# A change to a kernel

A Trainium2 kernel in raw Bass. Each change is traced through the code before it is run; then its result is given, and at the end why.

## The inputs

From the reference program:

~~~python
kernel_name = 'mk_prb_d1_jaxref_r8_709e4a'
_drawn_inputs = setup_inputs
def setup_inputs(seed: int=0):
    np.random.seed(seed)
    _w = jnp.asarray
    def _L0_attn_setup():
        import jax, jax.numpy as jnp
        import numpy as np
        B, S, D = (4, 256, 256)
        H, HD = (16, 128)
        key = jax.random.key(seed)
        ks = jax.random.split(key, 5)
        sd = 1.0 / np.sqrt(D)
        return {'hidden_states': jax.random.normal(ks[0], (B, S, D), dtype=jnp.float32), 'Wq': jax.random.uniform(ks[1], (D, H * HD), jnp.float32, -sd, sd), 'Wk': jax.random.uniform(ks[2], (D, H * HD), jnp.float32, -sd, sd), 'Wv': jax.random.uniform(ks[3], (D, H * HD), jnp.float32, -sd, sd), 'Wo': jax.random.uniform(ks[4], (H * HD, D), jnp.float32, -sd, sd)}
    _L0_attn_in = _L0_attn_setup()
    def _L0_ffn_setup():
        import jax, jax.numpy as jnp
        import numpy as np
        HID = 256
        INTER = 1024
        NEXP = 8
        TOPK = 2
        EPS = 1e-05
        def _mock_fused_moe(x, selected_experts, routing_weights, expert_weight):
            y = jnp.einsum('bsh,hd->bsd', x, expert_weight)
            scale = routing_weights.sum(axis=-1, keepdims=True)
            return y * scale
        key = jax.random.key(seed)
        ks = jax.random.split(key, 6)
        s = lambda fan_in: 1.0 / np.sqrt(fan_in)
        return {'hidden_states': jax.random.normal(ks[0], (4, 512, HID), dtype=jnp.float32), 'gate_w': jax.random.uniform(ks[1], (HID, NEXP), jnp.float32, -s(HID), s(HID)), 'up_w': jax.random.uniform(ks[2], (HID, INTER), jnp.float32, -s(HID), s(HID)), 'down_w': jax.random.uniform(ks[3], (INTER, HID), jnp.float32, -s(INTER), s(INTER)), 'expert_weight': jax.random.normal(ks[4], (HID, HID), dtype=jnp.float32), 'ln_gamma': jnp.ones((HID,), jnp.float32), 'ln_beta': jnp.zeros((HID,), jnp.float32)}
    _L0_ffn_in = _L0_ffn_setup()
    _d = {'L0_attn_hidden_states': _L0_attn_in['hidden_states'], 'L0_attn_Wq': _L0_attn_in['Wq'], 'L0_attn_Wk': _L0_attn_in['Wk'], 'L0_attn_Wv': _L0_attn_in['Wv'], 'L0_attn_Wo': _L0_attn_in['Wo'], 'L0_ffn_gate_w': _L0_ffn_in['gate_w'], 'L0_ffn_up_w': _L0_ffn_in['up_w'], 'L0_ffn_down_w': _L0_ffn_in['down_w'], 'L0_ffn_expert_weight': _L0_ffn_in['expert_weight'], 'L0_ffn_ln_gamma': _L0_ffn_in['ln_gamma'], 'L0_ffn_ln_beta': _L0_ffn_in['ln_beta']}
    _x0 = _d['L0_attn_hidden_states']
    _d['L0_attn_hidden_states'] = jax.random.normal(jax.random.fold_in(jax.random.key(seed), 1), (4, 1024, 256), dtype=_x0.dtype)
    del _x0
    return _d
def setup_inputs(seed=0):
    import zlib
    import numpy as np
    out = dict(_drawn_inputs(seed))
    spreads = {'L0_ffn_ln_gamma': (1.0, 0.2), 'L0_ffn_ln_beta': (0.0, 0.1)}
    factors = {}
    for name, (base, spread) in spreads.items():
        noise = np.random.default_rng([zlib.crc32(name.encode()), seed]).standard_normal(out[name].shape)
        drawn = base * np.exp(spread * noise) if base else spread * noise
        out[name] = jnp.asarray(drawn.astype(out[name].dtype))
    for name, factor in factors.items():
        out[name] = (out[name] * factor).astype(out[name].dtype)
    return out
~~~

## The kernel

This version passes the check below. Parts that the changes do not touch are left out, as marked.

~~~python
from contextlib import ExitStack
import concourse.bass as bass
from concourse import mybir
F32 = mybir.dt.float32
F32R = mybir.dt.float32r
BF16 = mybir.dt.bfloat16
I32 = mybir.dt.int32
ALU = mybir.AluOpType
ACT = mybir.ActivationFunctionType
AX = mybir.AxisListType
P = 128
EPS = 1e-5
MASKED = -1e30
RSQRT_GUESS = float(0x5F3759DF)
NEWTON = 3
TILES = 16
SLOTS = 24
UNITS = 12
HALVES = 4
WO_UNITS = 8
PARTS = 4
SLOT_BEGIN = [0, 4, 12, 16, 24]
PART_QK0, PART_QK1, PART_V, PART_O = range(4)
PROJ_BANK, SPARE0, SPARE1 = range(3)
def step_order(last):
    scores = {0: [4], 1: [5], 2: [6, 7], 4: [8], 5: [9], 6: [10], 8: [11],
              12: [12], 13: [13], 14: [14, 15], 16: [16], 17: [17], 18: [18], 19: [19]}
    weights = {0: PART_QK0, 3: PART_O, 6: PART_QK1, 9: PART_V}
    units = {3: [("proj", 0, PROJ_BANK), ("proj", 1, SPARE0)], 4: [("proj", 2, SPARE1)],
             7: [("wo", 0, PROJ_BANK)], 9: [("wo", 1, SPARE0)], 10: [("proj", 3, SPARE1)],
             13: [("wo", 2, PROJ_BANK)], 14: [("wo", 3, PROJ_BANK)],
# ... lines 32 to 37 stand in the diff
        now = [q for q in scores.get(s, []) if not (last and q >= TILES)]
        order += [("scores", q, None) for q in now]
        order += [u for u in units.get(s, []) if not (last and u[0] == "proj")]
        if first:
            order.append(("turn", s + 1, None))
        if s + 2 not in SLOT_BEGIN and s + 1 < SLOTS:
            order.append(("turn", s + 1 if end else s + 2, None))
        order += [("exp", q, None) for q in now]
        if s in weights and not (last and weights[s] != PART_O):
            order.append(("weights", weights[s], None))
        order.append(("pv", s, None))
        if end:
# ... lines 50 to 56 stand in the diff
    B, S, D = x.shape
    HEADS_D = wq.shape[1]
    INTER = up_w.shape[1]
    EXPERTS = gate_w.shape[1]
    KT = D // P
    NT = S // P
    CH = 512
    NC = S // CH
    TPC = CH // P
    IT = INTER // P
    PAIRS = HEADS_D // (2 * P)
    SCALE = float(P) ** -0.5
    GW = D + EXPERTS
    assert (D, S, KT, NT, NC, IT) == (256, 1024, 2, 8, 2, 8)
    x_v = x.rearrange("b (t p) d -> b p t d", p=P)
# ... lines 72 to 75 left out
    wo_v = wo.rearrange("(g s p) n -> g p s n", p=P, s=2)
    with ExitStack() as ctx:
        def sb(name, shape, dt=F32):
            return ctx.enter_context(nc.sbuf_tensor(name, shape, dt))
# ... lines 80 to 83 left out
        xT_hi, xT_lo = (sb(f"xT_{h}", [P, KT, S], F32R) for h in ("hi", "lo"))
        shared = sb("shared", [P, 16384], F32R)
        qk_hi = shared[:, 0:4096].rearrange("p (h m s) -> p h m s", h=2, m=2)
        qk_lo = shared[:, 4096:8192].rearrange("p (h m s) -> p h m s", h=2, m=2)
        v_hi = shared[:, 8192:10240].rearrange("p (t h c) -> p t h c", t=NT, h=2)
        v_lo = shared[:, 10240:12288].rearrange("p (t h c) -> p t h c", t=NT, h=2)
        oT_hi = shared[:, 12288:14336].rearrange("p (h s) -> p h s", h=2)
        oT_lo = shared[:, 14336:16384].rearrange("p (h s) -> p h s", h=2)
        hid_hi = [shared[:, 8192 * c:8192 * c + 4096].rearrange("p (i s) -> p i s", i=IT) for c in range(NC)]
        hid_lo = [shared[:, 8192 * c + 4096:8192 * c + 8192].rearrange("p (i s) -> p i s", i=IT) for c in range(NC)]
        prob = [sb("prob0", [P, TPC, CH]), sb("prob1", [P, TPC, S])]
        xn = prob[0][:, :, :].rearrange("p r (a d) -> p (r a) d", a=2)
        hid = prob[1][:, :, :].rearrange("p r (a s) -> p (r a) s", a=2)
        pT_hi, pT_lo = (sb(f"pT_{h}", [P, 3, CH], F32R) for h in ("hi", "lo"))
        pD_hi, pD_lo = (sb(f"pD_{h}", [P, 2 * P], F32R) for h in ("hi", "lo"))
        w_raw = sb("w_raw", [P, PARTS, 512])
        w_hi, w_lo = (sb(f"w_{h}", [P, PARTS, 512], F32R) for h in ("hi", "lo"))
        up_hi, up_lo = (sb(f"up_{h}", [P, KT, INTER], F32R) for h in ("hi", "lo"))
        down_hi, down_lo = (sb(f"down_{h}", [P, IT, D], F32R) for h in ("hi", "lo"))
        eg_hi, eg_lo = (sb(f"eg_{h}", [P, KT, GW], F32R) for h in ("hi", "lo"))
        up_raw = prob[1][:, 0:2, :]
        down_raw = prob[1][:, 2:4, :].rearrange("p r (a n) -> p (r a) n", n=D)
        acc = sb("acc", [P, NT, D])
        eg_raw = acc[:, :, :].rearrange("p t d -> p (t d)")[:, 0:KT * GW].rearrange("p (k n) -> p k n", k=KT)
        xin = sb("xin", [P, NT, D])
        y = sb("y", [P, NT, D])
        gamma_b, beta_b = sb("gamma_b", [P, D]), sb("beta_b", [P, D])
        ident = sb("ident", [P, P])
# ... lines 112 to 117 stand in the diff
        ps_scores = [bank("ps_scores0", 2), bank("ps_scores1", 2)]
        ps_turn = [bank("ps_turn0"), bank("ps_turn1")]
        ps_out, ps_proj = bank("ps_out"), bank("ps_proj")
        banks = [ps_scores[0][:, 0:512], ps_scores[0][:, 512:1024], ps_scores[1][:, 0:512],
                 ps_scores[1][:, 512:1024], ps_turn[0][:, :], ps_turn[1][:, :], ps_out[:, :], ps_proj[:, :]]
        unit_banks = [banks[7], banks[1], banks[3]]
        s_const = sem("constants_made")
        s_fraw = sem("ffn_weights_loaded")
        s_fhi, s_flo = sem("ffn_weights_hi"), sem("ffn_weights_lo")
        s_xin = sem("x_loaded")
        s_raw = [sem(f"weights_loaded{p}") for p in range(PARTS)]
        s_whi, s_wlo = ([sem(f"weights_{h}{p}") for p in range(PARTS)] for h in ("hi", "lo"))
        s_dve = sem("vector_chain")
        s_xn, s_xt, s_xthi, s_xtlo = sem("xn_made"), sem("xT_made"), sem("xT_hi_made"), sem("xT_lo_made")
        s_up, s_relu, s_hid, s_hhi, s_hlo = sem("up_done"), sem("relu_made"), sem("hid_made"), sem("hid_hi_made"), sem("hid_lo_made")
        s_dn, s_y, s_yn = sem("down_done"), sem("y_made"), sem("y_normed")
        s_pool, s_fin = sem("pool_chain"), sem("ffn_added")
        s_proj, s_projhi, s_projlo = sem("proj_done"), sem("proj_hi_made"), sem("proj_lo_made")
        s_sc, s_max, s_exp, s_rcp = (sem(n) for n in ("scores_done", "max_made", "exp_made", "rcp_made"))
# ... lines 137 to 143 stand in the diff
        def slot_of(s):
            h = max(i for i in range(HALVES) if SLOT_BEGIN[i] <= s)
            j, kt = h % 2, s - SLOT_BEGIN[h]
            return h, j, h // 2, kt, max(0, kt - 4 * j)
        def proj_out(u):
            if u < 8:
                h, m, c = u // 4, (u % 4) // 2, u % 2
                return qk_hi[:, h, m, c * CH:(c + 1) * CH], qk_lo[:, h, m, c * CH:(c + 1) * CH], m == 0
            t = 2 * (u - 8)
            flat = "p t h c -> p (t h c)"
            return v_hi[:, t:t + 2].rearrange(flat), v_lo[:, t:t + 2].rearrange(flat), False
        def wo_tiles(i):
            t = 4 * (i // 2 % 2) + 2 * (i % 2)
            return t, t + 1
        def turned(s):
            _, _, _, _, r = slot_of(s)
            if r == TPC - 1:
                return pD_hi[:, P:2 * P], pD_lo[:, P:2 * P], r * P
            return pT_hi[:, s % 3, r * P:CH], pT_lo[:, s % 3, r * P:CH], r * P
# ... lines 163 to 168 stand in the diff
            with nc.allow_non_contiguous_dma(reason="rows of 8 gate weights"):
                sp.dma_start(eg_raw[:, :, D:GW], gate_w.rearrange("(k p) n -> p k n", p=P)).then_inc(s_out, 16)
# ... lines 171 to 178 stand in the diff
                        raw = w_raw[:, part, :].rearrange("p (m k c) -> p m k c", m=2, k=KT)
                        sp.wait_ge(s_wlo[part], n + 1)
                        sp.dma_start(raw[:, 0], wq_v[g, h]).then_inc(s_raw[part], 16)
                        sp.dma_start(raw[:, 1], wk_v[g, h]).then_inc(s_raw[part], 16)
                    sp.wait_ge(s_wlo[PART_V], n + 1)
# ... lines 184 to 194 stand in the diff
            pool.affine_select(out=ident[:, :], in_=ident[:, :], compare_op=ALU.not_equal, fill=1.0, base=0,
                               pattern=[[-1, P]], channel_multiplier=1).then_inc(s_pool, 1)
            pool.affine_select(out=mask_bf[:, :], in_=mask_bf[:, :], compare_op=ALU.is_ge, fill=MASKED, base=0,
                               pattern=[[-1, P]], channel_multiplier=1).then_inc(s_const, 1)
            pool.wait_ge(s_pool, 3)
            pool.tensor_copy(ident_bf[:, :], ident[:, :]).then_inc(s_const, 1)
# ... lines 201 to 206 stand in the diff
                    split_lo(b * PAIRS, part)
                for t in range(NT):
                    pool.wait_ge(s_yn, b * NT + t + 1)
                    pool.tensor_tensor(y[:, t, :], y[:, t, :], gamma_b[:, :], ALU.mult).then_inc(s_pool, 1)
                    pool.wait_ge(s_pool, b * 2 * NT + 2 * t + 4)
                    pool.tensor_tensor(y[:, t, :], y[:, t, :], beta_b[:, :], ALU.add).then_inc(s_pool, 1)
# ... lines 213 to 218 stand in the diff
                    split_lo(n + 1, PART_QK0)
                    split_lo(n, PART_O)
                    split_lo(n + 1, PART_QK1)
                    split_lo(n + 1, PART_V)
                split_lo(b * PAIRS + PAIRS - 1, PART_O)
        @block.tensor
        def _(pe):
            def three(ps, w_parts, m_parts, first, final):
                for i, (a, c) in enumerate(((0, 1), (1, 0), (0, 0))):
                    mm = pe.matmul(ps, w_parts[a], m_parts[c], start=first and i == 0, stop=final and i == 2)
                return mm
            def xT(k, lo, n):
                return xT_hi[:, k, lo:lo + n], xT_lo[:, k, lo:lo + n]
            def proj_products(ps, u):
                if u < 8:
                    h, m, c = u // 4, (u % 4) // 2, u % 2
                    part = (PART_QK0, PART_QK1)[h]
                    for k in range(KT):
                        at = (m * KT + k) * P
                        mm = three(ps, (w_hi[:, part, at:at + P], w_lo[:, part, at:at + P]), xT(k, c * CH, CH), k == 0, k == KT - 1)
                else:
                    for a in range(2):
                        for k in range(KT):
                            w = slice(k * 2 * P, (k + 1) * 2 * P)
                            mm = three(ps[:, a * 256:(a + 1) * 256], xT(k, (2 * (u - 8) + a) * P, P),
                                       (w_hi[:, PART_V, w], w_lo[:, PART_V, w]), k == 0, k == KT - 1)
                mm.then_inc(s_proj, 1)
            def scores(q):
                _, j, h, _, i = tile_of(q)
                width = (i + 1) * P
                ps = ps_scores[q % 2]
                qs = slice(i * P, (i + 1) * P)
                for c in range(j + 1):
                    w = min(CH, max(width - c * CH, 2 * P))
# ... lines 253 to 259 stand in the diff
                        if i == 8:
                            pe.wait_ge(s_projlo, n * UNITS + 8)
                        if i == 16:
                            pe.wait_ge(s_projlo, n * UNITS + UNITS + 4)
                        pe.wait_ge(s_exp, n * TILES + i - 1)
                        if tile_of(i)[1] == 1:
                            pe.wait_ge(*free[1 + i % 2])
                            free[1 + i % 2] = (s_exp, n * TILES + i + 1)
# ... lines 268 to 273 stand in the diff
                            pe.wait_ge(s_ptlo, n * SLOTS + i - 1)
                        for r in range(r0, TPC):
                            mm = pe.transpose(ps_turn[i % 2][:, r * P:(r + 1) * P], prob[j][:, r, kt * P:(kt + 1) * P], ident[:, :])
                        mm.then_inc(s_pt, 1)
                    elif kind == "pv":
                        h, j, hd, kt, r0 = slot_of(i)
                        if i == 0:
                            pe.wait_ge(s_projlo, n * UNITS + UNITS)
                        if kt == 0:
                            pe.wait_ge(s_otlo, n * HALVES + h + 1)
                        pe.wait_ge(s_ptlo, n * SLOTS + i + 1)
                        if r0 == TPC - 1:
                            m, cols = (pD_hi[:, :], pD_lo[:, :]), slice(CH - 2 * P, CH)
                        else:
                            m, cols = (pT_hi[:, i % 3, r0 * P:CH], pT_lo[:, i % 3, r0 * P:CH]), slice(r0 * P, CH)
                        three(ps_out[:, cols], (v_hi[:, kt, hd, :], v_lo[:, kt, hd, :]), m, kt == 0,
                              kt == 4 * j + 3).then_inc(s_pv, 1)
                    elif kind == "proj":
                        pe.wait_ge(*free[where])
                        if i in (0, 4, 8):
                            pe.wait_ge(s_wlo[(PART_QK0, PART_QK1, PART_V)[i // 4]], n + 3)
                        proj_products(unit_banks[where], i)
                        free[where] = (s_projlo, n * UNITS + UNITS + i + 1)
                    elif kind == "wo":
                        h, w = i // 4, slice(i // 4 * D, (i // 4 + 1) * D)
                        pe.wait_ge(*free[where])
                        if i == 0:
                            pe.wait_ge(s_wlo[PART_O], n + 2)
                        pe.wait_ge(s_otlo, n * HALVES + i // 2 + 2)
                        for a, t in enumerate(wo_tiles(i)):
                            mm = three(unit_banks[where][:, a * D:(a + 1) * D], (oT_hi[:, h, t * P:(t + 1) * P], oT_lo[:, h, t * P:(t + 1) * P]),
# ... lines 305 to 322 stand in the diff
                        pe.wait_ge(s_xtlo, b * 4 + 2 * (c + 1))
                    if e >= 4:
                        pe.wait_ge(s_relu, b * 16 + e - 3)
                    for k in range(KT):
                        w = slice(i * P, (i + 1) * P)
                        mm = three(banks[e % 4], (up_hi[:, k, w], up_lo[:, k, w]), xT(k, c * CH, CH), k == 0, k == KT - 1)
                    mm.then_inc(s_up, 1)
                for t in range(NT):
                    c = t // TPC
# ... lines 332 to 337 stand in the diff
                        three(banks[2 + t % 2][:, 0:GW], xT(k, t * P, P), (eg_hi[:, k, :], eg_lo[:, k, :]), k == 0, k == KT - 1)
                    if t % TPC == 0:
                        pe.wait_ge(s_hlo, b * 16 + 8 * (c + 1))
                    for i in range(IT):
# ... lines 342 to 354 stand in the diff
                            pe.wait_ge(s_y, b * NT + NT)
                            pe.wait_ge(s_projlo, n0 * UNITS + 4)
                        if i >= 2:
                            pe.wait_ge(s_exp, n0 * TILES + i - 1)
                        scores(i)
# ... lines 360 to 370 stand in the diff
                return act.activation(dst, src, ACT.Copy, scale=scale)
            def weights_hi(n, part):
                act.wait_ge(s_raw[part], n * (32 if part <= PART_QK1 else 16) + (32 if part <= PART_QK1 else 16))
                hi(w_hi[:, part, :], w_raw[:, part, :]).then_inc(s_whi[part], 1)
            def proj_hi(ps, n, u):
                dst, _, is_q = proj_out(u)
                act.wait_ge(s_proj, n * UNITS + u + 1)
                hi(dst, ps, SCALE if is_q else 1.0).then_inc(s_projhi, 1)
            def exp(n, q):
                _, j, _, r, i = tile_of(q)
                w = (i + 1) * P
# ... lines 382 to 388 stand in the diff
                    elif kind == "turn":
                        dst, _, at = turned(i)
                        act.wait_ge(s_pt, n * SLOTS + i + 1)
                        hi(dst, ps_turn[i % 2][:, at:CH]).then_inc(s_pthi, 1)
                    elif kind == "out":
                        act.wait_ge(s_pv, n * SLOTS + SLOT_BEGIN[i + 1])
                        hi(oT_hi[:, i // 2, (i % 2) * CH:(i % 2 + 1) * CH], ps_out[:, :]).then_inc(s_othi, 1)
                    elif kind == "weights":
                        if i == PART_O:
                            act.wait_ge(s_acc, n * WO_UNITS + 1)
# ... lines 399 to 416 stand in the diff
                for e in range(NC * IT):
                    if e >= IT:
                        act.wait_ge(s_hlo, b * 16 + e - IT + 1)
                    act.wait_ge(s_up, b * 16 + e + 1)
                    act.activation(hid[:, e % IT, :], banks[e % 4], ACT.Relu).then_inc(s_relu, 1)
                    if e > 0:
# ... lines 423 to 437 stand in the diff
        @block.vector
        def _(dve):
            def proj_lo(ps, n, u):
                h_, l_, is_q = proj_out(u)
                dve.wait_ge(s_projhi, n * UNITS + u + 1)
                if is_q:
                    ins = dve.scalar_tensor_tensor(out=l_, in0=ps, scalar=SCALE, in1=h_, op0=ALU.mult, op1=ALU.subtract)
                else:
                    ins = dve.tensor_tensor(l_, ps, h_, ALU.subtract)
                ins.then_inc(s_projlo, 1)
            def maximum(n, q):
                _, _, _, _, i = tile_of(q)
# ... lines 450 to 456 stand in the diff
                    elif kind == "turn":
                        h_, l_, at = turned(i)
                        dve.wait_ge(s_pthi, n * SLOTS + i + 1)
                        dve.tensor_tensor(l_, ps_turn[i % 2][:, at:CH], h_, ALU.subtract).then_inc(s_ptlo, 1)
                    elif kind == "out":
                        cols = slice((i % 2) * CH, (i % 2 + 1) * CH)
                        dve.wait_ge(s_othi, n * HALVES + i + 1)
                        dve.tensor_tensor(oT_lo[:, i // 2, cols], ps_out[:, :], oT_hi[:, i // 2, cols], ALU.subtract).then_inc(s_otlo, 1)
                        four = slice(4 * i, 4 * i + 4)
                        dve.reciprocal(prob_rcp[:, four], prob_sum[:, four]).then_inc(s_rcp, 1)
                    elif kind == "proj":
                        proj_lo(unit_banks[where], n + 1, i)
                    elif kind == "wo":
                        dve.wait_ge(s_rcp, n * HALVES + i // 2 + 1)
                        dve.wait_ge(s_acc, n * WO_UNITS + (1 if i < 4 else i - 2))
                        dve.wait_ge(s_wo, n * WO_UNITS + i + 1)
                        for a, t in enumerate(wo_tiles(i)):
                            q = 4 * (i // 2) + t % 4
# ... lines 475 to 538 stand in the diff
                                      ALU.subtract).then_inc(s_hlo, 1)
                for e in range(NC * IT):
                    dve.wait_ge(s_relu, b * 16 + e + 1)
                    r = hid[:, e % IT, :]
                    dve.tensor_tensor(r, r, r, ALU.mult).then_inc(s_hid, 1)
                    if e > 0:
                        hidden_lo(e - 1)
                hidden_lo(NC * IT - 1)
                for t in range(NT):
# ... lines 548 to 566 stand in the diff
    import numpy as _np
    import concourse.bacc as _bacc
    from concourse import mybir as _mybir
    from concourse.bass_utils import run_bass_kernel_spmd as _run
    nc = _bacc.Bacc("TRN2", target_bir_lowering=False, num_devices=1)
    arrays, args = {}, []
    for name in _INS:
        a = _np.ascontiguousarray(inputs[name])
        arrays[f"in_{name}_dram"] = a
        args.append(nc.dram_tensor(f"in_{name}_dram", a.shape, _mybir.dt.from_np(a.dtype), kind="ExternalInput").ap())
    shape = inputs[_INS[0]].shape
    out = nc.dram_tensor("out_0_dram", shape, _mybir.dt.float32, kind="ExternalOutput").ap()
# ... lines 579 to 581 left out
~~~

## The check

Each version is built for the chip and then run in the instruction-level simulator with its race detector on. The run must end, and the outputs must be finite and agree with the reference within bounds. A version can fail by a data race, a semaphore race, a deadlock, NaN or inf, wrong values, a read of memory that it has not written, or a refusal by the build. The simulator fills memory that was never written with NaN and refuses most reads of bytes that still belong to an earlier tile.

## Change 1, to the kernel above

~~~diff
--- before.py
+++ after.py
@@ -32,6 +32,11 @@
              15: [("proj", 4, PROJ_BANK), ("proj", 5, SPARE0)], 16: [("proj", 6, SPARE1)],
              18: [("wo", 4, PROJ_BANK)], 20: [("wo", 5, SPARE0)],
              21: [("proj", 7, SPARE1)], 22: [("proj", 8, PROJ_BANK)], 23: [("proj", 9, SPARE1)]}
+    if last:
+        norms = {14: [("moments", 0, None)], 16: [("normed", 0, None)], 17: [("normed", 1, None)],
+                 18: [("xturn", 0, SPARE1)], 19: [("xturn", 1, SPARE0)], 21: [("xturn", 2, SPARE1)],
+                 22: [("xturn", 3, PROJ_BANK)]}
+        units = {s: units.get(s, []) + norms.get(s, []) for s in range(SLOTS)}
     order = [("turn", 0, None)]
     for s in range(SLOTS):
         first, end = s in SLOT_BEGIN, s + 1 in SLOT_BEGIN
@@ -50,7 +55,7 @@
             order.append(("out", SLOT_BEGIN.index(s + 1) - 1, None))
     if not last:
         order += [("proj", 10, PROJ_BANK), ("proj", 11, SPARE0)]
-    return order + [("wo", 6, SPARE1), ("wo", 7, PROJ_BANK)]
+    return order + [("wo", 6, SPARE1 if not last else SPARE0), ("wo", 7, PROJ_BANK)]
 FIRST_ORDER = [("scores", 0), ("exp", 0), ("proj", 8), ("scores", 1), ("exp", 1), ("proj", 9),
                ("scores", 2), ("exp", 2), ("proj", 10), ("scores", 3), ("exp", 3), ("proj", 11)]
 def layer_kernel(nc, x, wq, wk, wv, wo, gate_w, up_w, down_w, expert_w, gamma, beta, out):
@@ -112,6 +117,7 @@
         ident_bf, mask_bf = sb("ident_bf", [P, P], BF16), sb("mask_bf", [P, P], BF16)
         stats = sb("stats", [P, NT, 6])
         mean, var, rstd, tmp, half = (sb(n, [P, NT]) for n in ("mean", "var", "rstd", "tmp", "half"))
+        mean_x, rstd_x = sb("mean_x", [P, NT]), sb("rstd_x", [P, NT])
         top8 = sb("top8", [P, NT, 8])
         top2 = sb("top2", [P, NT])
         neg_max, prob_sum, prob_rcp = (sb(n, [P, TILES]) for n in ("neg_max", "prob_sum", "prob_rcp"))
@@ -137,7 +143,8 @@
         s_pt, s_pthi, s_ptlo, s_pv = sem("turned"), sem("pT_hi_made"), sem("pT_lo_made"), sem("pv_done")
         s_othi, s_otlo = sem("oT_hi_made"), sem("oT_lo_made")
         s_wo, s_acc, s_out = sem("wo_done"), sem("acc_added"), sem("acc_loaded_or_stored")
-        CHAIN = 3 * (8 + 4 * NEWTON) + 2 * NT
+        MOMENTS = 8 + 3 * NEWTON
+        CHAIN = 3 * MOMENTS + 2 * NT
         def tile_of(q):
             h = q // 4
             return h, h % 2, (h // 2) % 2, q % 4, 4 * (h % 2) + q % 4
@@ -163,6 +170,7 @@
         block = ctx.enter_context(nc.Block())
         @block.sync
         def _(sp):
+            sp.dma_start(xin[:, :, :], x_v[0]).then_inc(s_xin, 16)
             sp.dma_start(up_raw, up_w.rearrange("(k p) n -> p k n", p=P)).then_inc(s_fraw, 16)
             sp.dma_start(down_raw, down_w.rearrange("(k p) n -> p k n", p=P)).then_inc(s_fraw, 16)
             sp.dma_start(eg_raw[:, :, 0:D], expert_w.rearrange("(k p) n -> p k n", p=P)).then_inc(s_out, 16)
@@ -171,8 +179,6 @@
             sp.dma_start(gamma_b[:, :], gamma.rearrange("(a d) -> a d", a=1).broadcast_to([P, D])).then_inc(s_fraw, 16)
             sp.dma_start(beta_b[:, :], beta.rearrange("(a d) -> a d", a=1).broadcast_to([P, D])).then_inc(s_fraw, 16)
             with sp.Fori(0, B) as b:
-                sp.wait_ge(s_fin, b * NT + 1)
-                sp.dma_start(xin[:, :, :], x_v[b]).then_inc(s_xin, 16)
                 with sp.Fori(0, PAIRS) as g:
                     n = b * PAIRS + g
                     for h, part in ((0, PART_QK0), (1, PART_QK1)):
@@ -184,11 +190,12 @@
                     sp.dma_start(w_raw[:, PART_V, :].rearrange("p (k c) -> p k c", k=KT), wv_v[g]).then_inc(s_raw[PART_V], 16)
                     sp.wait_ge(s_wlo[PART_O], n + 1)
                     sp.dma_start(w_raw[:, PART_O, :].rearrange("p (s c) -> p s c", s=2), wo_v[g]).then_inc(s_raw[PART_O], 16)
+                sp.wait_ge(s_fin, b * NT + NT)
+                sp.dma_start(xin[:, :, :], x_v[(b + 1) % B]).then_inc(s_xin, 16)
         @block.gpsimd
         def _(pool):
             for part in range(PARTS):
                 pool.memset(w_raw[:, part, 0:1], 0.0).then_inc(s_wlo[part], 1)
-            pool.memset(xin[:, 0, 0:1], 0.0).then_inc(s_fin, 1)
             pool.memset(ident[:, :], 0.0).then_inc(s_pool, 1)
             pool.memset(mask_bf[:, :], 0.0).then_inc(s_pool, 1)
             pool.wait_ge(s_pool, 2)
@@ -201,6 +208,9 @@
             def split_lo(n, part):
                 pool.wait_ge(s_whi[part], n + 1)
                 pool.tensor_tensor(w_lo[:, part, :], w_raw[:, part, :], w_hi[:, part, :], ALU.subtract).then_inc(s_wlo[part], 1)
+            for i, (raw, h_, l_) in enumerate(((up_raw, up_hi, up_lo), (down_raw, down_hi, down_lo), (eg_raw, eg_hi, eg_lo))):
+                pool.wait_ge(s_fhi, i + 1)
+                pool.tensor_tensor(l_[:, :, :], raw, h_[:, :, :], ALU.subtract).then_inc(s_flo, 1)
             pool.wait_ge(s_fraw, 64)
             with pool.Fori(0, B) as b:
                 for part in (PART_QK0, PART_QK1, PART_V):
@@ -213,6 +223,7 @@
                     pool.wait_ge(s_pool, b * 2 * NT + 2 * t + 5)
                     if t == 0:
                         pool.wait_ge(s_out, b * 16 + 32)
+                        pool.wait_ge(s_flo, 3)
                     pool.tensor_tensor(acc[:, t, :], y[:, t, :], xin[:, t, :], ALU.add).then_inc(s_fin, 1)
                 with pool.Fori(0, PAIRS - 1) as g:
                     n = b * PAIRS + g
@@ -253,7 +264,7 @@
                     ks = slice(c * CH, c * CH + w)
                     three(ps[:, ks], (qk_hi[:, h, 0, qs], qk_lo[:, h, 0, qs]), (qk_hi[:, h, 1, ks], qk_lo[:, h, 1, ks]), True, c < j)
                 pe.matmul(ps[:, qs], ident_bf[:, :], mask_bf[:, :], start=False, stop=True).then_inc(s_sc, 1)
-            def step(n, last):
+            def step(b, n, last):
                 free = [(s_acc, n * WO_UNITS + 1), (s_projlo, n * UNITS + UNITS), (s_acc, n * WO_UNITS + 1)]
                 for kind, i, where in step_order(last):
                     if kind == "scores":
@@ -268,6 +279,8 @@
                         scores(i)
                     elif kind == "turn":
                         h, j, _, kt, r0 = slot_of(i)
+                        if i == 0:
+                            pe.wait_ge(s_projlo, n * UNITS + 10)
                         if kt == 0:
                             pe.wait_ge(s_exp, n * TILES + 4 * (h + 1))
                         if i >= 2:
@@ -305,18 +318,22 @@
                                        (w_hi[:, PART_O, w], w_lo[:, PART_O, w]), True, True)
                         mm.then_inc(s_wo, 1)
                         free[where] = (s_acc, n * WO_UNITS + i + 2)
+                    elif kind == "xturn":
+                        pe.wait_ge(*free[where])
+                        x_transposed(unit_banks[where], b + 1, i)
+                        free[where] = (s_xtlo, b * 4 + 4 + i + 1)
+            def x_transposed(ps, b, g):
+                pe.wait_ge(s_xn, b * NT + TPC * (g // 2 + 1))
+                for r in range(TPC):
+                    mm = pe.transpose(ps[:, r * P:(r + 1) * P], xn[:, TPC * (g // 2) + r, (g % 2) * P:(g % 2 + 1) * P], ident[:, :])
+                mm.then_inc(s_xt, 1)
             pe.wait_ge(s_const, 2)
+            for g in range(4):
+                x_transposed(banks[4 + g], 0, g)
             with pe.Fori(0, B) as b:
                 n0 = b * PAIRS
                 pe.wait_ge(s_acc, n0 * WO_UNITS + 1)
-                for c in range(NC):
-                    pe.wait_ge(s_xn, b * NT + TPC * (c + 1))
-                    for k in range(KT):
-                        for r in range(TPC):
-                            mm = pe.transpose(banks[4 + 2 * c + k][:, r * P:(r + 1) * P],
-                                              xn[:, TPC * c + r, k * P:(k + 1) * P], ident[:, :])
-                        mm.then_inc(s_xt, 1)
-                pe.wait_ge(s_flo, 3)
+                pe.wait_ge(s_flo, 1)
                 for e in range(NC * IT):
                     c, i = e // IT, e % IT
                     if i == 0:
@@ -332,6 +349,7 @@
                     toks = slice((t % TPC) * P, (t % TPC + 1) * P)
                     if t == 0:
                         pe.wait_ge(s_relu, b * 16 + 16)
+                        pe.wait_ge(s_flo, 3)
                     if t >= 2:
                         pe.wait_ge(s_y, b * NT + t - 1)
                     for k in range(KT):
@@ -342,13 +360,12 @@
                         mm = three(banks[t % 2][:, 0:D], (hid_hi[c][:, i, toks], hid_lo[c][:, i, toks]),
                                    (down_hi[:, i, :], down_lo[:, i, :]), i == 0, i == IT - 1)
                     mm.then_inc(s_dn, 1)
-                    if t >= TPC:
-                        for u in (2 * (t - TPC), 2 * (t - TPC) + 1):
-                            if u in (0, 4):
-                                pe.wait_ge(s_wlo[u // 4], n0 + 2)
-                            if u >= 2:
-                                pe.wait_ge(s_projlo, n0 * UNITS + u - 1)
-                            proj_products(banks[7 - u % 2], u)
+                for u in range(8):
+                    if u in (0, 4):
+                        pe.wait_ge(s_wlo[u // 4], n0 + 2)
+                    if u >= 4:
+                        pe.wait_ge(s_projlo, n0 * UNITS + u - 3)
+                    proj_products(banks[4 + u % 4], u)
                 for kind, i in FIRST_ORDER:
                     if kind == "scores":
                         if i == 0:
@@ -360,11 +377,11 @@
                     elif kind == "proj":
                         if i == 8:
                             pe.wait_ge(s_wlo[PART_V], n0 + 2)
-                        pe.wait_ge(s_projlo, n0 * UNITS + i - 1)
-                        proj_products(banks[7 - i % 2], i)
+                        pe.wait_ge(s_projlo, n0 * UNITS + i - 3)
+                        proj_products(banks[4 + i % 4], i)
                 with pe.Fori(0, PAIRS - 1) as g:
-                    step(b * PAIRS + g, False)
-                step(b * PAIRS + PAIRS - 1, True)
+                    step(b, b * PAIRS + g, False)
+                step(b, b * PAIRS + PAIRS - 1, True)
         @block.scalar
         def _(act):
             def hi(dst, src, scale=1.0):
@@ -382,7 +399,7 @@
                 act.wait_ge(s_max, n * TILES + q + 1)
                 act.activation(prob[j][:, r, 0:w], ps_scores[q % 2][:, 0:w], ACT.Exp, bias=neg_max[:, q % TILES:q % TILES + 1],
                                accum_out=prob_sum[:, q % TILES:q % TILES + 1]).then_inc(s_exp, 1)
-            def step(n, last):
+            def step(b, n, last):
                 for kind, i, where in step_order(last):
                     if kind == "exp":
                         exp(n, i)
@@ -399,18 +416,23 @@
                         weights_hi(n if i == PART_O else n + 1, i)
                     elif kind == "proj":
                         proj_hi(unit_banks[where], n + 1, i)
+                    elif kind == "xturn":
+                        x_hi(unit_banks[where], b + 1, i)
+            def x_hi(ps, b, g):
+                act.wait_ge(s_xt, b * 4 + g + 1)
+                hi(xT_hi[:, g % 2, (g // 2) * CH:(g // 2 + 1) * CH], ps).then_inc(s_xthi, 1)
             act.wait_ge(s_fraw, 64)
             act.wait_ge(s_out, 32)
             hi(up_hi[:, :, :], up_raw).then_inc(s_fhi, 1)
             hi(down_hi[:, :, :], down_raw).then_inc(s_fhi, 1)
             hi(eg_hi[:, :, :], eg_raw).then_inc(s_fhi, 1)
+            for g in range(4):
+                x_hi(banks[4 + g], 0, g)
+            act.wait_ge(s_flo, 3)
             with act.Fori(0, B) as b:
                 n0 = b * PAIRS
                 for part in (PART_QK0, PART_QK1, PART_V):
                     weights_hi(n0, part)
-                for g in range(4):
-                    act.wait_ge(s_xt, b * 4 + g + 1)
-                    hi(xT_hi[:, g % 2, (g // 2) * CH:(g // 2 + 1) * CH], banks[4 + g]).then_inc(s_xthi, 1)
                 def hidden_hi(e):
                     act.wait_ge(s_hid, b * 16 + e + 1)
                     hi(hid_hi[e // IT][:, e % IT, :], hid[:, e % IT, :]).then_inc(s_hhi, 1)
@@ -423,15 +445,15 @@
                         hidden_hi(e - 1)
                 hidden_hi(NC * IT - 1)
                 for u in range(8):
-                    proj_hi(banks[7 - u % 2], n0, u)
+                    proj_hi(banks[4 + u % 4], n0, u)
                 for kind, i in FIRST_ORDER:
                     if kind == "exp":
                         exp(n0, i)
                     elif kind == "proj":
-                        proj_hi(banks[7 - i % 2], n0, i)
+                        proj_hi(banks[4 + i % 4], n0, i)
                 with act.Fori(0, PAIRS - 1) as g:
-                    step(b * PAIRS + g, False)
-                step(b * PAIRS + PAIRS - 1, True)
+                    step(b, b * PAIRS + g, False)
+                step(b, b * PAIRS + PAIRS - 1, True)
                 act.wait_ge(s_acc, b * PAIRS * WO_UNITS + PAIRS * WO_UNITS + 1)
                 act.dma_start(out_v[b], acc[:, :, :]).then_inc(s_out, 16)
             act.wait_ge(s_out, 16 * B + 32)
@@ -450,7 +472,7 @@
                 dve.wait_ge(s_sc, n * TILES + q + 1)
                 dve.tensor_reduce(neg_max[:, q % TILES:q % TILES + 1], ps_scores[q % 2][:, 0:(i + 1) * P], AX.X, ALU.max,
                                   negate=True).then_inc(s_max, 1)
-            def step(n, last):
+            def step(b, n, last):
                 for kind, i, where in step_order(last):
                     if kind == "scores":
                         maximum(n, i)
@@ -475,64 +497,72 @@
                             last_add = dve.scalar_tensor_tensor(out=acc[:, t, :], in0=unit_banks[where][:, a * D:(a + 1) * D],
                                                                 scalar=prob_rcp[:, q:q + 1], in1=acc[:, t, :], op0=ALU.mult, op1=ALU.add)
                         last_add.then_inc(s_acc, 1)
+                    elif kind == "moments":
+                        dve.wait_ge(s_xin, b * 16 + 32)
+                        moments(b, xin, 0, NT, mean_x, rstd_x)
+                    elif kind == "normed":
+                        normed(i)
+                    elif kind == "xturn":
+                        x_lo(unit_banks[where], b + 1, i)
             dve.memset(ps_out[:, 0:1], 0.0).then_inc(s_otlo, 1)
             dve.memset(ps_proj[:, 0:1], 0.0).then_inc(s_acc, 1)
             dve.memset(pD_hi[:, 0:P].bitcast(F32), 0.0).then_inc(s_dve, 1)
             dve.memset(pD_lo[:, 0:P].bitcast(F32), 0.0).then_inc(s_dve, 1)
-            for i, (raw, h_, l_) in enumerate(((up_raw, up_hi, up_lo), (down_raw, down_hi, down_lo), (eg_raw, eg_hi, eg_lo))):
-                dve.wait_ge(s_fhi, i + 1)
-                dve.tensor_tensor(l_[:, :, :], raw, h_[:, :, :], ALU.subtract).then_inc(s_flo, 1)
-            dve.wait_ge(s_flo, 3)
+            before, done = 2 + MOMENTS, [2]
+            def link(b, ins):
+                done[0] += 1
+                ins.then_inc(s_dve, 1)
+                dve.wait_ge(s_dve, done[0] if b is None else b * CHAIN + before + done[0])
+            def moments(b, src, lo, k, mean, rstd):
+                ts = slice(lo, lo + k)
+                st = stats[:, ts, :]
+                for t in range(lo, lo + k):
+                    last = dve.bn_stats(stats[:, t, :], src[:, t, :])
+                link(b, last)
+                link(b, dve.tensor_tensor(tmp[:, ts], st[:, :, 1], st[:, :, 4], ALU.subtract))
+                dve.tensor_tensor(mean[:, ts], st[:, :, 1], st[:, :, 4], ALU.add)
+                dve.tensor_tensor(half[:, ts], st[:, :, 2], st[:, :, 5], ALU.add)
+                link(b, dve.scalar_tensor_tensor(out=var[:, ts], in0=tmp[:, ts], scalar=0.25, in1=tmp[:, ts], op0=ALU.mult, op1=ALU.mult))
+                link(b, dve.scalar_tensor_tensor(out=half[:, ts], in0=half[:, ts], scalar=1.0 / D, in1=var[:, ts], op0=ALU.mult, op1=ALU.add))
+                dve.tensor_scalar(mean[:, ts], mean[:, ts], 0.5, None, ALU.mult)
+                link(b, dve.tensor_scalar(var[:, ts], half[:, ts], EPS, None, ALU.add))
+                link(b, dve.tensor_scalar(half[:, ts].bitcast(I32), var[:, ts].bitcast(I32), 1, None, ALU.logical_shift_right))
+                link(b, dve.tensor_scalar(rstd[:, ts].bitcast(I32), half[:, ts].bitcast(I32), -1.0, RSQRT_GUESS, ALU.mult, ALU.add))
+                link(b, dve.tensor_scalar(half[:, ts], var[:, ts], 0.5, None, ALU.mult))
+                for _ in range(NEWTON):
+                    link(b, dve.tensor_tensor(tmp[:, ts], rstd[:, ts], half[:, ts], ALU.mult))
+                    link(b, dve.scalar_tensor_tensor(out=tmp[:, ts], in0=tmp[:, ts], scalar=-1.0, in1=rstd[:, ts], op0=ALU.mult, op1=ALU.mult))
+                    link(b, dve.scalar_tensor_tensor(out=rstd[:, ts], in0=tmp[:, ts], scalar=1.5, in1=rstd[:, ts], op0=ALU.add, op1=ALU.mult))
+            def normed(half_of_tiles):
+                for t in range(TPC * half_of_tiles, TPC * (half_of_tiles + 1)):
+                    dve.tensor_scalar(xn[:, t, :], xin[:, t, :], mean_x[:, t:t + 1], rstd_x[:, t:t + 1],
+                                      ALU.subtract, ALU.mult).then_inc(s_xn, 1)
+            def x_lo(ps, b, g):
+                dst = slice((g // 2) * CH, (g // 2 + 1) * CH)
+                dve.wait_ge(s_xthi, b * 4 + g + 1)
+                dve.tensor_tensor(xT_lo[:, g % 2, dst], ps, xT_hi[:, g % 2, dst], ALU.subtract).then_inc(s_xtlo, 1)
+            dve.wait_ge(s_xin, 16)
+            moments(None, xin, 0, NT, mean_x, rstd_x)
+            normed(0)
+            normed(1)
+            for g in range(4):
+                x_lo(banks[4 + g], 0, g)
             with dve.Fori(0, B) as b:
                 n0 = b * PAIRS
-                done = [2]
-                def link(ins):
-                    done[0] += 1
-                    ins.then_inc(s_dve, 1)
-                    dve.wait_ge(s_dve, b * CHAIN + done[0])
-                def moments(src, lo, k):
-                    ts = slice(lo, lo + k)
-                    st = stats[:, ts, :]
-                    for t in range(lo, lo + k):
-                        last = dve.bn_stats(stats[:, t, :], src[:, t, :])
-                    link(last)
-                    link(dve.tensor_tensor(tmp[:, ts], st[:, :, 1], st[:, :, 4], ALU.subtract))
-                    dve.tensor_tensor(mean[:, ts], st[:, :, 1], st[:, :, 4], ALU.add)
-                    dve.tensor_tensor(half[:, ts], st[:, :, 2], st[:, :, 5], ALU.add)
-                    link(dve.scalar_tensor_tensor(out=var[:, ts], in0=tmp[:, ts], scalar=0.25, in1=tmp[:, ts], op0=ALU.mult, op1=ALU.mult))
-                    link(dve.scalar_tensor_tensor(out=half[:, ts], in0=half[:, ts], scalar=1.0 / D, in1=var[:, ts], op0=ALU.mult, op1=ALU.add))
-                    dve.tensor_scalar(mean[:, ts], mean[:, ts], 0.5, None, ALU.mult)
-                    link(dve.tensor_scalar(var[:, ts], half[:, ts], EPS, None, ALU.add))
-                    link(dve.tensor_scalar(half[:, ts].bitcast(I32), var[:, ts].bitcast(I32), 1, None, ALU.logical_shift_right))
-                    link(dve.tensor_scalar(rstd[:, ts].bitcast(I32), half[:, ts].bitcast(I32), -1.0, RSQRT_GUESS, ALU.mult, ALU.add))
-                    link(dve.tensor_scalar(half[:, ts], var[:, ts], 0.5, None, ALU.mult))
-                    for _ in range(NEWTON):
-                        link(dve.tensor_tensor(tmp[:, ts], rstd[:, ts], rstd[:, ts], ALU.mult))
-                        link(dve.tensor_tensor(tmp[:, ts], tmp[:, ts], half[:, ts], ALU.mult))
-                        link(dve.tensor_scalar(tmp[:, ts], tmp[:, ts], -1.0, 1.5, ALU.mult, ALU.add))
-                        link(dve.tensor_tensor(rstd[:, ts], tmp[:, ts], rstd[:, ts], ALU.mult))
+                done[0] = 0
                 def feed_forward_sum(t):
                     dve.wait_ge(s_dn, b * NT + t + 1)
                     dve.tensor_copy(y[:, t, :], banks[t % 2][:, 0:D])
-                    link(dve.max(top8[:, t, :], banks[2 + t % 2][:, D:GW]))
-                    link(dve.tensor_tensor(top2[:, t:t + 1], top8[:, t, 0:1], top8[:, t, 1:2], ALU.add))
+                    link(b, dve.max(top8[:, t, :], banks[2 + t % 2][:, D:GW]))
+                    link(b, dve.tensor_tensor(top2[:, t:t + 1], top8[:, t, 0:1], top8[:, t, 1:2], ALU.add))
                     dve.scalar_tensor_tensor(out=y[:, t, :], in0=banks[2 + t % 2][:, 0:D], scalar=top2[:, t:t + 1], in1=y[:, t, :],
                                              op0=ALU.mult, op1=ALU.add).then_inc(s_y, 1)
                 def normed_y(c):
                     dve.wait_ge(s_y, b * NT + TPC * (c + 1))
-                    moments(y, TPC * c, TPC)
+                    moments(b, y, TPC * c, TPC, mean, rstd)
                     for t in range(TPC * c, TPC * (c + 1)):
                         dve.tensor_scalar(y[:, t, :], y[:, t, :], mean[:, t:t + 1], rstd[:, t:t + 1],
                                           ALU.subtract, ALU.mult).then_inc(s_yn, 1)
-                dve.wait_ge(s_xin, b * 16 + 16)
-                moments(xin, 0, NT)
-                for t in range(NT):
-                    dve.tensor_scalar(xn[:, t, :], xin[:, t, :], mean[:, t:t + 1], rstd[:, t:t + 1],
-                                      ALU.subtract, ALU.mult).then_inc(s_xn, 1)
-                for g in range(4):
-                    dst = slice((g // 2) * CH, (g // 2 + 1) * CH)
-                    dve.wait_ge(s_xthi, b * 4 + g + 1)
-                    dve.tensor_tensor(xT_lo[:, g % 2, dst], banks[4 + g], xT_hi[:, g % 2, dst], ALU.subtract).then_inc(s_xtlo, 1)
                 def hidden_lo(e):
                     dve.wait_ge(s_hhi, b * 16 + e + 1)
                     dve.tensor_tensor(hid_lo[e // IT][:, e % IT, :], hid[:, e % IT, :], hid_hi[e // IT][:, e % IT, :],
@@ -548,19 +578,18 @@
                     feed_forward_sum(t)
                     if t == TPC - 1:
                         normed_y(0)
-                    if t >= TPC:
-                        proj_lo(banks[7 - 0], n0, 2 * (t - TPC))
-                        proj_lo(banks[7 - 1], n0, 2 * (t - TPC) + 1)
                 normed_y(1)
-                assert done[0] - 2 == CHAIN, done[0] - 2
+                for u in range(8):
+                    proj_lo(banks[4 + u % 4], n0, u)
                 for kind, i in FIRST_ORDER:
                     if kind == "scores":
                         maximum(n0, i)
                     elif kind == "proj":
-                        proj_lo(banks[7 - i % 2], n0, i)
+                        proj_lo(banks[4 + i % 4], n0, i)
                 with dve.Fori(0, PAIRS - 1) as g:
-                    step(b * PAIRS + g, False)
-                step(b * PAIRS + PAIRS - 1, True)
+                    step(b, b * PAIRS + g, False)
+                step(b, b * PAIRS + PAIRS - 1, True)
+                assert done[0] == CHAIN
 _INS = ["L0_attn_hidden_states", "L0_attn_Wq", "L0_attn_Wk", "L0_attn_Wv", "L0_attn_Wo", "L0_ffn_gate_w",
         "L0_ffn_up_w", "L0_ffn_down_w", "L0_ffn_expert_weight", "L0_ffn_ln_gamma", "L0_ffn_ln_beta"]
 def kernel(**inputs):
~~~

### Trace

1. Hunks in order.
- `step_order`: the last step gains "moments", "normed" and "xturn" entries, and wo 6 moves to SPARE0.
- New `mean_x`, `rstd_x`. CHAIN is rebuilt from MOMENTS = 8 + 3·3 = 17.
- SP: x[0] loads first, and later loads move to the end of b with `(b + 1) % B`. The s_fin memset goes.
- Pool: takes the three FFN lo splits (s_flo) and waits s_flo 3 before writing acc.
- PE: turn 0 gains a s_projlo wait; `x_transposed` runs before the loop and in the last step; projections use banks 4..7, four deep, after all t.
- ACT: `x_hi` moves, with a s_flo 3 wait before the loop.
- DVE: moments, normed and x_lo are restructured, with a shorter Newton step.

2. DVE count. Links in `moments`: last bn_stats, tmp, var, half, var+EPS, shift, guess, half·0.5 make 8, plus 3·3 = 17. CHAIN = 51 + 16 = 67. Per b: 8 tiles·2 = 16, two `normed_y` = 34, one x moments = 17, which gives 67 and satisfies the assert. Before the loop, `done` runs from 3 to 19 and `before` = 19, so the first looped wait is 20. The pairs loop calls `step(..., False)`, which contains no link.

3. Newton: tmp = r·(v/2); tmp = (tmp·-1)·r = -v r²/2; r = (tmp + 1.5)·r. This is the same formula as the removed four operations. Each result is linked. The unlinked `mean` and `half` writes precede a linked instruction on the same FIFO engine, and that instruction's count is waited before they are read.

4. Is xin overwritten too early? SP waits `s_fin >= b*8+8`. With the memset gone, b=0 needs 8 adds and b=1 needs 16, exactly what Pool emits. The adds follow s_yn, which follows DVE's old xin reads. No other wait on s_fin stands in the code. DVE wants `s_xin >= b*16+32`: at b=0 that is x[0] plus x[1]. At b=3 it is 80, and SP issued 1+4 loads. The last one reloads x[0], so it stays in bounds. The index uses a modulo on a loop expression; the printed lines do not show how the builder lowers it.

5. Can SP reach that load before DVE's slot 14 of the last step? Its last weight waits need `s_wlo >= n+1`, meaning splits through n-1, all before or early in that step. Nothing there depends on the new moments, so no cycle arises.

6. xn aliases `prob[0]`. Does normed(0) at s=16 overwrite probabilities still to be transposed? Half 2 owns slots 12..15. Turn 15 is emitted at s=13, and DVE's lo for it waits s_pthi, behind ACT's wait on s_pt. DVE therefore passes that PE read before s=16. Half 3 uses `prob[1]`. The exp writes for q 8..11 also precede those turns. In the next b, exp 0 into `prob[0]` follows s_sc, and PE issues that matmul after the four xturns; MATMULs complete in program order. Closed.

7. PSUM in the last step, with its `free` entries.
- Scores 14 leaves free[1] = s_exp n·16+15; scores 15 leaves free[2] = s_exp n·16+16.
- xturn 0 (bank 3, s=18) waits the latter. xturn 1 (bank 1, s=19) waits the former.
- wo 5 (bank 1, s=20) waits s_xtlo 4b+6. xturn 2 (bank 3) waits 4b+5.
- xturn 3 (bank 7) waits wo 4's s_acc n·8+6. wo 6 (bank 1) waits wo 5's n·8+7. wo 7 (bank 7) waits s_xtlo 4b+8.

The pre-loop part made four s_xtlo, so entry i of iteration b makes 4b+5+i. The counts agree.

8. Does the next FFN write bank 3 before x_lo 2 has read it? PE already waited s_xtlo 4b+8 at wo 7, and s_acc at the loop top covers wo 6 and 7. The FFN's own waits become 4(b+1)+2 and 4(b+1)+4, both met.

9. xT overwrite. The last step filters out "proj", and the preceding step ends with proj 10 and 11. `x_hi` waits s_xt, incremented after those matmuls. `x_lo` waits s_xthi. No reader of the old xT remains.

10. Pre-loop transposes into banks 4..7 no longer sit behind s_acc, while DVE memsets ps_out and ps_proj. The wait `s_xn >= 4` comes from DVE instructions after both memsets, with strict FIFO and many waited links between, so the memsets are done. ident is behind s_const 2.

11. Projection rotation, bank 4+u%4. u=4 waits s_projlo n0·12+1, i.e. u=0. u=8 waits +5, releasing u=4's bank; u=11 waits +8, releasing u=7's. Turn 0 waits +10, which clears proj 8 from bank 4 and proj 9 from bank 5. pv 0 waits +12 for banks 6 and 7. On entry, turn banks were cleared through s_ptlo before pv 22 and 23, ps_out by s_otlo before wo 6, and ps_proj by s_acc. At b=0 all four are cleared by s_xtlo 4.

12. Overlay `shared`: u 0..7 overwrite hid halves of c=0 and v units those of c=1. All down matmuls now precede both, and ACT writes only after s_proj. Scores 0 waits s_projlo +4 (units 0..3) and s_y 8.

13. FFN splits on Pool. Raw copies sit in `prob[1]` and acc. ACT's relu into hid (`prob[1]`) follows s_flo 3, and Pool's acc write does too. PE uses up_lo after s_flo 1 (up is split first) and eg/down after 3. Is F32R output from Pool new? `split_lo` already does it, SBUF to SBUF. All shapes match.

14. Startup cycle? SP x → DVE s_xn → PE s_xt → ACT x_hi → DVE x_lo. ACT hi → Pool s_flo → ACT. Pool makes s_const before it waits s_fhi. The graph is acyclic. In the steps PE, ACT and DVE walk one list, and each new wait among them names an earlier entry, work before that step or, in an `xturn` entry, that same entry in the order PE, ACT, DVE.

15. Is acc read by DVE's wo after Pool's adds? Pool's PART_O split follows the adds, PE's wo 0 waits it, and s_wo reaches DVE. y is rewritten in the next b only after DVE passed s_xin, which implies s_fin 8b+8.

16. Space per partition: xT 16384, shared 65536, prob 24576, pT 12288, pD 2048, w 24576, up 16384, down 16384, eg 4224, acc/xin/y 24576, gamma/beta 2048, ident 512, bf16 pair 512, small 832. The sum is 210880; adding 64 gives 210944, against about 208 KiB. Lines 80 to 83 are left out.

17. Weighing: the riskiest new access is normed's write into `prob[0]` inside the last step, closed by `dve.wait_ge(s_pthi, n * SLOTS + i + 1)` for slot 15. Bank sharing is closed by the `free` entries. The residual doubt is the modulo index. The forecast is a pass.

Verdict before the run: it passes the check (chance of passing: 87 in 100).

### Result

The version passed the check.

## Why change 1 passed

A near version failed with a data race:

~~~text
RaceCondition: Single-core race (core 0)
WRITE(prob1) without proper synchronization with prior op READ(prob1) which is Pool instruction #16, but this WRITE is only synchronized with Pool instructions through #15.
Prior Instruction I-135 :  PL TensorTensor wait:S[ffn_weights_hi]>=2 out=[dt.float32r@down_lo_set:[[2048, 128], [1, 2048]]] in=[dt.float32@prob1_set+2048:[[4096, 128], [1, 2048]], dt.float32r@down_hi_set:[[2048, 128], [1, 2048]]] op=AluOpType.subtract  update:S[ffn_weights_lo]++1
[cut]
~~~

From that version to this one:

~~~diff
--- before.py
+++ after.py
@@ -429,4 +429,5 @@
             for g in range(4):
                 x_hi(banks[4 + g], 0, g)
+            act.wait_ge(s_flo, 3)
             with act.Fori(0, B) as b:
                 n0 = b * PAIRS
~~~

The place that could most easily break is `prob[1]`. It holds `up_raw` in rows 0:2 and `down_raw` in rows 2:4, and it is also `hid`, the target of ACT's Relu. `down_raw` starts at element 2048, which is where `hid` block 4 starts (4 × 512).

The old kernel made the lo splits on DVE, and PE waited `pe.wait_ge(s_flo, 3)` before any up product, so every Relu came after all three splits. The change moves the splits to Pool and weakens that PE wait to `pe.wait_ge(s_flo, 1)`. PE's next `s_flo` wait, for 3, stands only after `pe.wait_ge(s_relu, b * 16 + 16)`, too late for the Relus.

ACT's `act.wait_ge(s_flo, 3)` before its loop restores the order. The near version lacks only that line. Its message names the unordered reader: Pool #16, the split with `in=[dt.float32@prob1_set+2048...]` and `down_lo_set`. Synchronization through #15 fits the up split covered by `s_flo` 1. The writer is not named; likely it is the Relu for e = 4, the first to reach element 2048.

The rule comes from the code and the message: a write over staged bytes must be ordered after every earlier reader of them, as here directly by `s_flo`. The Trainium skill's architecture overview agrees that engines are ordered only through semaphores.

On a chip. No chip run of this version is shown, and a pass in the simulator leaves that open.

The trace in hindsight. The forecast was right. Step 13 decided it: it puts the raw copies in `prob[1]` and closes ACT's Relu with `s_flo` 3, the line the near version lacks. It did not work out that `hid` block 4 meets `down_raw`, and step 17 ranked the `xn` write as riskier.

Step 9 is false where it says "the preceding step ends with proj 10 and 11": the list ends with `("wo", 6, ...)` and `("wo", 7, PROJ_BANK)`, after those two. Its conclusion holds, since both projections still precede the last step.

Step 12 is false where it says that the v units overwrite the hid halves of c=1: `v_hi` and `v_lo` cover elements 8192 to 12288 of `shared`, which is `hid_hi[1]` alone, while `hid_lo[1]` lies under `oT_hi` and `oT_lo`. Its conclusion holds, since all down matmuls precede the writes to either.

The pass settles, for the build and simulator, the doubt of step 4 over `(b + 1) % B` and that of step 16 over space, which rested on left-out lines 80 to 83.

To carry over. When a split that reads a staging buffer moves to another engine and a consumer's wait is lowered from the last count to the first, check each later writer of the aliased buffer for a wait that covers the last split reading its bytes.
